# A change to a kernel

A Trainium2 kernel in raw Bass. Each change is traced through the code before it is run; then its result is given, and at the end why.

## The inputs

From the reference program:

~~~python
kernel_name = 'mk_xattn_ffn_d2_seqx_r8_7f0c51'
~~~

The reference program's inputs, by name, type and shape:

~~~text
x: float32 [32, 128, 128]
ctx_1024: float32 [32, 77, 128]
mask_1x1xSxS2_ik0: int32 [1, 1, 128, 77]
L0_xattn_wq: float32 [1024, 128]
L0_xattn_wk: float32 [256, 128]
L0_xattn_wv: float32 [256, 128]
L0_xattn_wo: float32 [128, 1024]
L0_xattn_q_norm_w: float32 [64]
L0_xattn_k_norm_w: float32 [64]
L0_ffn_wg: float32 [8, 128]
L0_ffn_w1: float32 [8, 256, 128]
L0_ffn_w3: float32 [8, 256, 128]
L0_ffn_w2: float32 [8, 128, 256]
L1_xattn_w_q: float32 [128, 128]
L1_xattn_w_k: float32 [128, 128]
L1_xattn_w_v: float32 [128, 128]
L1_xattn_w_o: float32 [128, 128]
L1_ffn_wqkv: float32 [2, 128, 1536]
L1_ffn_q_scale: float32 [2, 64]
L1_ffn_k_scale: float32 [2, 64]
L1_ffn_wo: float32 [2, 512, 128]
L1_ffn_ln_g: float32 [2, 128]
L1_ffn_ln_b: float32 [2, 128]
L1_ffn_w1: float32 [2, 128, 682]
L1_ffn_b1: float32 [2, 682]
L1_ffn_w2: float32 [2, 341, 128]
L1_ffn_b2: float32 [2, 128]
~~~

## The kernel

This version passes the check below. Parts that the changes do not touch are left out, as marked.

~~~python
from contextlib import ExitStack
import numpy as np
import concourse.bass as bass
from concourse import mybir
F32 = mybir.dt.float32
F32R = mybir.dt.float32r
BF16 = mybir.dt.bfloat16
I32 = mybir.dt.int32
U32 = mybir.dt.uint32
ALU = mybir.AluOpType
ACT = mybir.ActivationFunctionType
AX = mybir.AxisListType
NB = 32
T = 128
D = 128
SK = 77
# ... lines 17 to 19 left out
H1, DH1 = 16, 8
DEPTH, HL, DL = 2, 8, 64
WINDOW = 64
HID = int(D * 4 * 2 / 3)
# ... lines 24 to 31 left out
SEG = 2
# ... lines 33 to 35 left out
NT = TB * 2 + NE
# ... lines 37 to 40 left out
        self.i, self.phase, self.n, self.unroll, self.part = i, phase, n, unroll, part
        self.static = type(i) is int
    def b(self, lag):
        if self.static and not 0 <= self.i - lag < self.n:
            return None
        return self.i - lag
    def m(self, lag, size):
        return (self.phase - lag) % size
    def seen(self, lag):
        return not self.static or self.i >= lag
    def upto(self, lag, base=0):
        last = min(self.i - lag, self.n - 1) if self.static else self.i - lag
        return last + base + 1
def pipeline(eng, n, lags, unroll, body, parts=None, between=None, first_step=0, last_step=None, until=None):
    assert lags % unroll == 0 and (n - lags) % unroll == 0
    ends = (parts or []) + [n if until is None else until]
    for i in range(first_step, lags):
        body(It(i, i % unroll, n, unroll, 0))
    for part, end in enumerate(ends):
        first = lags if part == 0 else ends[part - 1]
        assert (end - first) % unroll == 0
        if part > 0 and between is not None:
            between(part - 1)
        with eng.Fori(first, end - unroll + 1, unroll) as r:
            for u in range(unroll):
                body(It(r + u, u, n, unroll, part))
    for i in range(ends[-1], n + lags if last_step is None else last_step):
        body(It(i, i % unroll, n, unroll, len(ends) - 1))
    if between is not None and last_step is None:
        between(len(ends) - 1)
def step(n, unroll, body, i, *of):
    body(It(i, i % unroll, n, unroll, 0 if i < n else 1), *of)
def past(b):
    return type(b) is not int or b >= 0
def nth(n, j, k):
    return (n - 1) * k + j
def count(b, j=1, k=1, base=0):
    return (b + base) * k + j
def program(nc, out, x_in, ctx_in, mask_in, wq0_in, wkv0_in, wo0_in, nrm0_in, wg_in, w1e_in, w3e_in, w2e_in,
            l1_in, wqkv_in, qks_in, wol_in, lng_in, w1l_in, b1l_in, w2l_in,
            ident_in, band_in, rot_in, keyi_in, head_in):
    with ExitStack() as ctx:
# ... lines 83 to 86 left out
        def at(name, shape, dt=F32):
            size = 2 if dt == BF16 else 4
            for n in shape[1:]:
                size *= n
            t = nc.alloc_sbuf_tensor_at(name, shape, dt, offset=room[0])
            room[0] += (size + 31) // 32 * 32
            assert room[0] <= nc.sbuf_usable_end, name
            return t
        R = [ctx.enter_context(nc.psum_tensor(f"slot{i}", [128, 2, 512], F32)) for i in range(4)]
# ... lines 96 to 102 left out
        ident = at("ident", [128, 128])
# ... lines 104 to 108 left out
        onesz = at("onesz", [128, 4, 4, DH1])
# ... lines 110 to 170 left out
        stage = at("stage", [128, 2, 2048])
# ... lines 172 to 195 left out
        w1l = [[at(f"w1l{l}{p}", [128, 2 * HID], F32R) for p in "hl"] for l in range(DEPTH)]
# ... lines 197 to 223 left out
        a["pT"] = at("a_pT", [128, 16, 128])
        a["oT"] = at("a_oT", [128, 2, 8, 128])
        room[0] = ctx_end
        c_ = {}
        c_["yg"] = at("c_yg", [128, 4, 2, 128])
        c_["gi"] = at("c_gi", [128, 4, 2], U32)
        c_["xn"] = at("ac_xn", [128, 2, 128])
        c_["xT"] = at("c_xT", [128, 2, 128])
        c_["c"] = at("c_c", [128, 4, SK])
        c_["qT"] = [at(f"c_qT{p}", [128, 2, 128], F32R) for p in "hl"]
# ... lines 234 to 244 stand in the diff
        Z = at("Z", [128, NB, D])
        d = {}
        after_start = room[0]
        d["p"] = at("d_p", [128, 2, 8, 128])
        d["pT"] = at("d_pT", [128, 8, 128])
# ... lines 250 to 284 left out
        def S(name):
            if name not in made:
                made[name] = sem(name)
            return made[name]
        def load(e):
# ... lines 290 to 293 left out
            e.dma_start(stage[:, 0, 0:1024], wq0_in).then_inc(S("stage0_in"), 16)
            e.dma_start(stage[:, 1, 0:512], wkv0_in).then_inc(S("stage1_in"), 16)
            e.dma_start(X[:, 0:NB // 2, :], x_in[:, 0:half].rearrange("p (b d) -> p b d", d=D)).then_inc(S("x0_in"), 16)
            for dst, src in ((ident, ident_in), (band, band_in), (mask, mask_in), (nrm0, nrm0_in), (wg, wg_in)):
# ... lines 298 to 305 left out
            for n, src in enumerate((w1e_in, w3e_in)):
                e.wait_ge(S("split"), n + 1)
                e.dma_start(stage[:, n, :], src).then_inc(S(f"stage{n}_in"), 16)
# ... lines 309 to 312 left out
        def split_act(e):
            for n, (dst, w) in enumerate(((wq0[0][:], 1024), (wkv0[0][:], 512))):
                e.wait_ge(S(f"stage{n}_in"), 16)
                e.activation(dst, stage[:, n, 0:w], ACT.Copy).then_inc(S("high"), 1)
            e.wait_ge(S("const_in"), 16 * N_CONST)
            e.activation(identb[:], ident[:], ACT.Copy).then_inc(S("high"), 1)
            for k in range(4):
                e.activation(bandb[:, k, :], band[:], ACT.Copy).then_inc(S("high"), 1)
        def half_of_experts(w, n):
            return w[:, :, INTER * n:INTER * n + INTER]
        def staged_experts(n):
            return stage[:, n, :].rearrange("p (a b) -> p a b", b=INTER)
        def split_expert_act(e, n):
            e.wait_ge(S(f"stage{n}_in"), 32)
            e.activation(half_of_experts(w13[0], n), staged_experts(n), ACT.Copy).then_inc(S("high"), 1)
        def split_expert_dve(e, n):
            e.wait_ge(S("high"), 7 + n + 1)
            e.tensor_tensor(half_of_experts(w13[1], n), staged_experts(n), half_of_experts(w13[0], n).bitcast(F32),
                            ALU.subtract).then_inc(S("split"), 1)
        def split_dve(e):
# ... lines 333 to 337 left out
            e.memset(onesz[:], 0.0).then_inc(S("const"), 1)
            e.memset(a["kb"][:], 0.0).then_inc(S("const"), 1)
            for n, ((hi, lo), w) in enumerate(((wq0, 1024), (wkv0, 512))):
                e.wait_ge(S("high"), n + 1)
                e.tensor_tensor(lo[:], stage[:, n, 0:w], hi[:].bitcast(F32), ALU.subtract).then_inc(S("split"), 1)
# ... lines 343 to 349 left out
            for j in range(4):
                e.memset(onesz[:, j, j, :], 1.0).then_inc(S("c_const"), 1)
# ... lines 352 to 378 left out
        def apart(e):
            e.sem_inc(S("apart"), 1)
# ... lines 381 to 386 left out
        def after_half(it):
            return it.phase if it.part == 1 and not (it.static and it.i >= NB) else None
        def a_tensor(e):
            e.wait_ge(S("split"), 2)
            e.wait_ge(S("const"), 4)
            e.wait_ge(S("counted"), 9)
            def router(it):
# ... lines 394 to 411 left out
                if b5 is not None:
# ... lines 413 to 415 left out
                    e.transpose(R[0][:, 0, 0:128], r_["xn"][:, it.m(5, 8), :], ident[:]).then_inc(S("r_p"), 1)
# ... lines 417 to 438 left out
            def values(it, between=None):
                b = it.b(3)
                if b is not None:
                    if it.seen(1):
                        e.wait_ge(S("ac_v"), it.upto(1))
# ... lines 444 to 448 left out
                    e.wait_ge(S("ac_pTa"), count(b))
                    e.wait_ge(S("ac_pTb"), count(b))
# ... lines 451 to 458 left out
                    mm.then_inc(S("ac_PV"), 1)
# ... lines 460 to 477 left out
            def body(it):
                b = it.b(2)
                if b is not None:
                    if it.seen(4):
                        e.wait_ge(S("ac_oTe"), it.upto(4))
                    if it.static:
                        if it.seen(2):
                            e.wait_ge(S("ac_v"), it.upto(2))
# ... lines 486 to 517 left out
                if b is not None:
                    e.wait_ge(S("a_qTe"), count(b))
                    e.wait_ge(S("a_kTe"), count(b))
                    for half, slot in ((0, 2), (1, 3)):
                        if half == 0:
                            if it.seen(3):
                                e.wait_ge(S("ac_pTa"), it.upto(3))
                        else:
                            if it.seen(3):
                                e.wait_ge(S("ac_pTb"), it.upto(3))
# ... lines 528 to 538 left out
                if b is not None:
                    e.wait_ge(S("ac_xn"), count(b))
                    e.transpose(R[0][:, 1, 384:512], a["xn"][:, it.m(0, 2), :], ident[:]).then_inc(S("ac_xTp"), 1)
# ... lines 542 to 578 left out
        def a_scalar(e):
            def body(it):
                b = it.b(2)
                if b is not None:
                    e.wait_ge(S("a_qT"), count(b))
                    e.activation(a["qT"][:].rearrange("p (a c) t -> p a (c t)", a=2), R[1][:], ACT.Copy).then_inc(S("a_qTe"), 1)
# ... lines 585 to 597 left out
                if b is not None:
                    e.wait_ge(S("ac_PTa"), count(b))
                    e.activation(a["pT"][0:SK, 0:8, :].rearrange("p (a c) t -> p a (c t)", a=2), R[2][0:SK, :, :], ACT.Copy)\
                        .then_inc(S("ac_pTa"), 1)
                b = it.b(1)
                if b is not None:
                    if past(b - 1):
                        e.wait_ge(S("a_k"), count(b - 1, 2, 2))
                    e.activation(a["kr"][0:SK, :], R[1][0:SK, 0, 0:256], ACT.Copy).then_inc(S("a_ev"), 1)
                    e.activation(a["v"][0:SK, it.m(1, 4), :], R[1][0:SK, 0, 256:512], ACT.Copy).then_inc(S("ac_v"), 1)
                    if past(b - 1):
                        e.wait_ge(S("a_qT"), count(b - 1))
                    e.activation(a["q"][:].rearrange("p (a b) -> p a b", a=2), R[0][:], ACT.Copy).then_inc(S("a_ev"), 1)
# ... lines 611 to 617 left out
                if b is not None:
                    e.wait_ge(S("ac_PV"), count(b))
# ... lines 620 to 637 left out
        def exponentials(e, t, slot, half, nbank, nk, done, scale=None, head=lambda h: h):
# ... lines 639 to 649 left out
        def a_vector(e):
# ... lines 651 to 779 left out
            def second_half(it):
                b = it.b(3)
                if b is not None:
                    e.wait_ge(S("ac_PTb"), count(b))
                    e.tensor_copy(a["pT"][0:SK, 8:16, :].rearrange("p (a c) t -> p a (c t)", a=2), R[3][0:SK, :, :])\
                        .then_inc(S("ac_pTb"), 1)
# ... lines 786 to 930 left out
        def a_pool(e):
            e.wait_ge(S("ctx_in"), 16)
            def body(it):
                if it.static and it.i == 7:
                    e.wait_ge(S("cleared0"), 16)
                b = it.b(1)
                if b is not None:
                    e.wait_ge(S("a_var"), count(b, 2, 4))
                    e.tensor_tensor(a["rk"][0:SK, :], a["vvk"][0:SK, :], nhalf[0:SK, 0:4], ALU.pow).then_inc(S("a_k"), 1)
                    e.wait_ge(S("a_ev"), count(b, 3, 4))
                    e.wait_ge(S("a_k"), count(b, 1, 2))
                    if past(b - 1):
                        e.wait_ge(S("a_pj"), count(b - 1, 3, 3))
                    e.tensor_tensor(a["kn"][0:SK, :, :, :],
                                    a["kr"][0:SK, :].rearrange("p (h d) -> p h d", d=DH0).unsqueeze(2).to_broadcast([SK, 4, 2, DH0]),
                                    a["rk"][0:SK, :].unsqueeze(2).unsqueeze(3).to_broadcast([SK, 4, 2, DH0]),
                                    ALU.mult).then_inc(S("a_k"), 1)
                if it.static and 1 <= it.i < NB // ST:
                    first_roots(e, it.i)
                b = it.b(0)
                if b is not None:
                    split_context(e, a, it, b)
                scatter(e, it)
                b = it.b(2)
                if b is not None:
                    e.wait_ge(S("a_sum"), count(b, 2, 4))
                    normalize(e, a, slice(0, 8), SK).then_inc(S("ac_na"), 1)
                b = it.b(2)
                if b is not None:
                    e.wait_ge(S("a_sum"), count(b, 4, 4))
                    normalize(e, a, slice(8, 16), SK).then_inc(S("ac_nb"), 1)
                b = it.b(4)
                if b is not None:
                    e.wait_ge(S("ac_ve"), count(b))
                    root(e, b).then_inc(S("ac_rs"), 1)
                b = it.b(1)
                if b is not None:
                    e.wait_ge(S("a_var"), count(b, 4, 4))
                    if past(b - 2):
                        e.wait_ge(S("ac_expb"), count(b - 2))
                    e.tensor_tensor(a["rq"][:, it.m(1, 2), :], a["vvq"][:], nhalf[:, 0:16], ALU.pow).then_inc(S("a_rq"), 1)
# ... lines 972 to 974 left out
            pipeline(e, NB, 16, 8, body, [A_PART], cleared)
        def split_context(e, t, it, b):
            m = it.m(0, 4)
            if past(it.i - 4):
# ... lines 979 to 981 left out
            apart(e)
            e.tensor_tensor(t["c"][1][:, m:m + 1, :], rows(ctx_sb, b), t["c"][0][:, m:m + 1, :].bitcast(F32),
                            ALU.subtract).then_inc(S("ac_cl"), 1)
        LAST = SEG * NT - 1
        def first_batch(it, lag, upto=0):
            return it.static and 0 <= it.i - lag <= upto
        def tile_bank(it):
            return bank(it.m(0, 2)) if not it.static else bank(1) if it.i < HEAD else bank(0)
        def b_tensor(e):
            t = g_
            expert_of = [e.alloc_register(f"expert_of{j}") for j in range(8)]
            def body(it):
                b = it.b(0)
                if b is not None:
                    m = it.m(0, 4)
                    if first_batch(it, 0):
                        e.wait_ge(S("ac_xl"), count(NB - 1))
                        e.wait_ge(S("a_kTe"), count(NB - 1))
                        e.wait_ge(S("split"), 4)
                    elif it.static:
# ... lines 1002 to 1005 left out
                    e.transpose(tile_bank(it)[:, 0:128], t["x"][:, m, :], ident[:]).then_inc(S("b_T1"), 1)
                b = it.b(1)
                if b is not None:
# ... lines 1009 to 1012 left out
                    if past(b - 2):
# ... lines 1014 to 1020 left out
                if b is not None:
                    q = it.m(2, 2)
                    if past(b - 2):
                        e.wait_ge(S("b_gT"), count(b - 2))
                    else:
                        e.wait_ge(S("ac_pTa"), count(NB - 1))
                    e.wait_ge(S("b_g"), count(b))
                    for c in range(2):
                        mm = e.transpose(bank(4 + q)[:, 128 * c:128 * c + 128], t["g"][:, q, 128 * c:128 * c + 128], ident[:])
                    mm.then_inc(S("b_T2"), 1)
                b = it.b(3)
                if b is not None:
                    q = it.m(3, 2)
                    k = e.snap(expert_of[it.m(3, 8)], min_val=0, max_val=NE - 1)
                    if past(b - 2):
                        e.wait_ge(S("b_ye"), count(b - 2))
                    else:
                        e.wait_ge(S("ac_pTb"), count(NB - 1))
# ... lines 1039 to 1042 left out
                    mm.then_inc(S("b_Y"), 1)
            return body
        def b_scalar(e):
            t = g_
            def body(it):
                b = it.b(0)
                if b is not None:
                    q = it.m(0, 2)
                    e.wait_ge(S("b_T1"), count(b))
                    if past(b - 2):
                        e.wait_ge(S("b_H"), count(b - 2))
                    e.activation(t["xT"][0][:, q, :], tile_bank(it)[:, 0:128], ACT.Copy).then_inc(S("b_xh"), 1)
                b = it.b(1)
                if b is not None:
                    q = it.m(1, 2)
                    e.wait_ge(S("b_H"), count(b))
                    e.activation(t["s"][:, q, :], bank(2 + q)[:, 0:INTER], ACT.Silu).then_inc(S("b_sil"), 1)
                b = it.b(2)
                if b is not None:
                    q = it.m(2, 2)
                    if past(b - 2):
                        e.wait_ge(S("b_Y"), count(b - 2))
                    e.wait_ge(S("b_T2"), count(b))
                    e.activation(t["gT"][:, q, :, :].rearrange("p a b -> p (a b)"), bank(4 + q)[:, 0:256], ACT.Copy).then_inc(S("b_gT"), 1)
            return body
        def b_vector(e):
            t = g_
            def body(it):
                b = it.b(0)
                if b is not None:
                    q = it.m(0, 2)
                    e.wait_ge(S("b_xh"), count(b))
                    e.tensor_tensor(t["xT"][1][:, q, :], tile_bank(it)[:, 0:128], t["xT"][0][:, q, :].bitcast(F32), ALU.subtract)\
                        .then_inc(S("b_xl"), 1)
                b = it.b(1)
                if b is not None:
                    q = it.m(1, 2)
                    if past(b - 2):
                        e.wait_ge(S("b_T2"), count(b - 2))
                    e.wait_ge(S("b_sil"), count(b))
                    e.tensor_tensor(t["g"][:, q, :], bank(2 + q)[:, INTER:2 * INTER], t["s"][:, q, :], ALU.mult).then_inc(S("b_g"), 1)
                b = it.b(3)
                if b is not None:
                    m = it.m(3, 4)
                    e.wait_ge(S("b_Y"), count(b))
                    if past(b - 4):
                        e.wait_ge(S(f"b_out{m // 2}"), 4 * (b - m))
                    e.tensor_copy(t["y"][:, m, :], bank(6 + m % 2)[:, 0:128]).then_inc(S("b_ye"), 1)
            return body
        def b_sync(e):
            t = g_
            read_at = [e.alloc_register(f"read_at{j}") for j in range(4)]
            def body(it):
                b = it.b(0)
                if b is not None:
                    m = it.m(0, 4)
                    if m == 0:
                        e.load(read_at, table["read"][0:1, bass.ds(b, 4)])
                    k = e.snap(read_at[m], min_val=0, max_val=NE * ROOM)
                    if past(b - 4):
                        e.wait_ge(S("b_T1"), count(b - 4))
                    e.dma_start(t["x"][:, m, :], xs[min(it.part, 1)][bass.ds(k, 128), :]).then_inc(S(f"b_x{m}"), 16)
                b = it.b(8)
                if b is not None and it.m(8, 2) == 1:
                    m = it.m(8, 4)
                    e.wait_ge(S("b_ye"), count(b))
                    h = b // NT if it.static else it.part // 2
                    e.dma_start(ys[h][bass.ds((b - 1 - NT * h) * 128, 256), :].rearrange("(k p) d -> p k d", p=128),
                                t["y"][:, m - 1:m + 1, :]).then_inc(S(f"b_out{m // 2}"), 16)
# ... lines 1112 to 1116 left out
            def between(part):
                if part == 0:
                    routed(1)
            routed(0)
            pipeline(e, SEG * NT, 8, 4, body, [NT, NT + 8], between)
        d_weights = ((0, slice(0, 1536), wqkv[0], 48), (1, slice(0, 1536), wqkv[1], 48),
                     (0, slice(0, 2 * HID), w1l[0], 64), (0, slice(2 * HID, 4 * HID), w1l[1], 64))
        def split_layers_act(e, n):
            half, cols, (hi, _), value = d_weights[n]
            e.wait_ge(S(f"stage{half}_in"), value)
            e.activation(hi[:], stage[:, half, cols], ACT.Copy).then_inc(S("high"), 1)
        def split_layers_dve(e, n):
# ... lines 1129 to 1134 stand in the diff
                if it.static and it.i == 2:
                    e.wait_ge(S("b_xl"), LAST + 1 - TAIL)
                    e.wait_ge(S("c_const"), 5)
                if it.static and it.i == 3:
                    e.wait_ge(S("b_xl"), LAST + 1)
                if it.static and it.i == 4:
                    e.wait_ge(S("b_gT"), LAST + 1)
# ... lines 1142 to 1147 stand in the diff
                        if half == 0:
                            if it.seen(6):
                                e.wait_ge(S("ac_pTb"), it.upto(6, NB))
                        else:
# ... lines 1152 to 1160 stand in the diff
                        e.wait_ge(S("c_sp"), count(b, 1, 3))
                        e.wait_ge(S("c_sp"), count(b, 3, 3))
                        if half == 0:
                            if it.seen(5):
                                e.wait_ge(S("ac_expa"), it.upto(5, NB))
                        else:
# ... lines 1167 to 1171 left out
                        for n, (w, x) in enumerate(((1, 0), (0, 1), (0, 0))):
# ... lines 1173 to 1189 left out
                    if it.seen(6):
                        e.wait_ge(S("ac_oTe"), it.upto(6, NB))
                    if it.seen(3):
                        e.wait_ge(S("ac_xh"), it.upto(3, NB))
                    if it.seen(7):
                        e.wait_ge(S("ac_add"), it.upto(7, NB))
# ... lines 1196 to 1211 stand in the diff
                    e.wait_ge(S("ac_xn"), count(b, base=NB))
                    e.transpose(R[0][:, 1, 128:256], t["xn"][:, it.m(2, 2), :], ident[:]).then_inc(S("ac_xTp"), 1)
                b = it.b(6)
                if b is not None:
                    e.wait_ge(S("ac_oTe"), count(b, base=NB))
                    e.matmul(R[0][:, 1, 256:384], t["oT"][:, it.m(6, 2), :], l1[:, 3, :], start=True, stop=True)\
                        .then_inc(S("ac_wo"), 1)
            return body
        def c_scalar(e):
            t = c_
            def body(it):
                if it.static and it.i == 3:
                    e.wait_ge(S("c_const"), 5)
                b = it.b(5)
# ... lines 1226 to 1233 stand in the diff
                    e.wait_ge(S("ac_mxa"), count(b, base=NB))
                    exponentials(e, p, 2, 0, 4, SK, S("ac_expa"))
                b = it.b(3)
                if b is not None:
# ... lines 1238 to 1245 stand in the diff
                    e.wait_ge(S("ac_mxb"), count(b, base=NB))
                    exponentials(e, p, 3, 1, 4, SK, S("ac_expb"))
            return body
        def c_vector(e):
            t = c_
# ... lines 1251 to 1256 left out
            def body(it):
# ... lines 1258 to 1266 left out
                if b is not None:
# ... lines 1268 to 1275 left out
                    apart(e)
                    e.bn_stats(st[:, 1, :], rows(X, b)).then_inc(S("c_st"), 1)
                    e.wait_ge(S("c_st"), count(b, 1, 3))
                    apart(e)
# ... lines 1280 to 1283 left out
                if b is not None:
                    e.wait_ge(S("ac_v"), count(b, base=NB))
                    e.scalar_tensor_tensor(out=t["qT"][1][:, it.m(3, 2), :], in0=R[0][:, 0, 0:128], scalar=float(DH1) ** -0.5,
# ... lines 1287 to 1299 left out
                elif b0 is not None:
                    e.wait_ge(S("ac_xTp"), count(b0, base=NB))
                elif b3 is not None:
                    e.wait_ge(S("ac_PV"), count(b3, base=NB))
                if b3 is not None:
                    e.wait_ge(S("ac_PV"), count(b3, base=NB))
# ... lines 1306 to 1313 left out
                if b4 is not None:
                    e.wait_ge(S("ac_add"), count(b4, base=NB))
                    apart(e)
# ... lines 1317 to 1323 left out
        def c_pool(e):
            e.wait_ge(S("ac_add"), count(NB - 1))
            e.wait_ge(S("r_w"), 11)
            e.memset(c_["vz"][:], 0.0).then_inc(S("c_const"), 1)
# ... lines 1328 to 1332 left out
            def second_half(part):
                if part == 0:
                    for m in range(2):
                        e.wait_ge(S(f"b_out{m}"), 16 * SEG * NT // 4)
            def body(it):
                b = it.b(0)
                if b is not None:
                    m = it.m(0, 4)
                    if past(b - 4):
                        e.wait_ge(S("c_mix"), count(b - 4, 2, 2))
                    apart(e)
                    e.tensor_copy(c_["gi"][:, m, :], r_["pos"][:, bass.ds(b, 1), :].rearrange("p a b -> p (a b)")).then_inc(S("c_gi"), 1)
                    e.wait_ge(S("c_gi"), count(b))
                    apart(e)
                    for k in range(2):
                        e.indirect_dma_start(c_["yg"][:, m, k, :], None, ys[it.part][:, :],
                                             bass.IndirectOffsetOnAxis(ap=c_["gi"][:, m, k:k + 1], axis=0)).then_inc(S(f"r_sc{m}"), 16)
                b = it.b(1)
                if b is not None:
                    e.wait_ge(S("c_st"), count(b, 3, 3))
                    root(e, b).then_inc(S("c_rs"), 1)
                b = it.b(2)
                if b is not None:
                    m = it.m(2, 4)
                    if past(it.i - 6):
                        e.wait_ge(S("c_proj"), count(it.i - 6))
                    apart(e)
                    e.tensor_copy(c_["c"][:, m:m + 1, :], rows(ctx_sb, b)).then_inc(S("ac_ch"), 1)
                b = it.b(6)
                if b is not None:
# ... lines 1363 to 1374 stand in the diff
            return R[2][:, 0, 128:256] if first_batch(it, 1) else R[1][:, 1, 128:256]
        def slot_free(e, l, n):
            if l == 0:
                if n == 0:
                    e.wait_ge(S("ac_add"), count(NB - 1, base=NB))
                    e.wait_ge(S("c_sp"), count(NB - 1, 3, 3))
                else:
                    e.wait_ge(S(("ac_pTb", "ac_expa", "ac_expb")[n - 1]), count(NB - 1, base=NB))
# ... lines 1383 to 1388 left out
        def da_tensor(e, l):
            t, B = d, NB * l
            def body(it):
                if it.static and it.i == 0 and l == 0:
                    e.wait_ge(S("split"), 8)
                    e.wait_ge(S("d_con"), 7)
                b = it.b(4)
                if b is not None:
# ... lines 1397 to 1399 left out
                    for c in range(8):
                        mm = e.transpose(R[2][:, c // 4, 128 * (c % 4):128 * (c % 4) + 128],
                                         t["A"][:, it.m(4, 2), 128 * c:128 * c + 128], ident[:])
                    mm.then_inc(S("d_qkTp"), 1)
                b = it.b(5)
                if b is not None:
# ... lines 1406 to 1408 left out
                    for c in range(8):
                        mm = e.transpose(R[3][:, c // 4, 128 * (c % 4):128 * (c % 4) + 128], t["p"][:, it.m(5, 2), c, :], ident[:])
                    mm.then_inc(S("d_PT"), 1)
                b = it.b(1)
                if b is not None:
                    if first_batch(it, 1):
                        slot_free(e, l, 2)
                    if first_batch(it, 2):
# ... lines 1417 to 1420 left out
                    e.transpose(z_bank(it), t["z"][:, it.m(1, 4), :], ident[:]).then_inc(S("d_zT"), 1)
                b = it.b(2)
                if b is not None:
                    if first_batch(it, 2):
# ... lines 1425 to 1442 left out
                if b is not None:
# ... lines 1444 to 1448 left out
                    for c in range(4):
                        mm = e.transpose(R[1][:, 1, 128 * c:128 * c + 128], t["on"][:, it.m(6, 2), 128 * c:128 * c + 128], ident[:])
                    mm.then_inc(S("d_OT"), 1)
                b = it.b(5)
                if b is not None:
                    e.wait_ge(S("d_pT"), count(b, base=B))
                    for h in range(HL):
                        mm = e.matmul(R[3][:, h // 4, 65 * (h % 4):65 * (h % 4) + 65], t["pT"][:, 4 * (h % 2) + h // 2, :],
# ... lines 1457 to 1459 left out
                if b is not None:
                    x = [x[:, it.m(1, 2), :] for x in t["hT"]]
                    if first_batch(it, 2):
                        slot_free(e, l, 0)
                    elif past(b - 1):
# ... lines 1465 to 1476 left out
        def da_scalar(e, l):
            t, B = d, NB * l
            def body(it):
                b = it.b(4)
                if b is not None:
                    e.wait_ge(S("d_qkTp"), count(b, base=B))
                    e.activation(t["qT"][:].rearrange("p (a c) t -> p a (c t)", a=2), R[2][:], ACT.Copy).then_inc(S("d_qkT"), 1)
                b = it.b(1)
                if b is not None:
                    e.wait_ge(S("d_zT"), count(b, base=B))
                    e.activation(t["hT"][0][:, it.m(1, 2), :], z_bank(it), ACT.Copy).then_inc(S("d_hh"), 1)
                b = it.b(5)
                if b is not None:
                    e.wait_ge(S("d_PT"), count(b, base=B))
                    e.activation(t["pT"][:].rearrange("p (a c) t -> p a (c t)", a=2), R[3][:], ACT.Copy).then_inc(S("d_pT"), 1)
                b = it.b(2)
                if b is not None:
                    e.wait_ge(S("d_vp"), count(b, base=B))
                    if past(b - 4):
                        e.wait_ge(S("d_PV"), count(b - 4, base=B))
                    e.activation(t["v1"][:, it.m(2, 4), :, 0:DL], R[1][:, 0, :].rearrange("p (a b) -> p a b", b=DL), ACT.Copy)\
                        .then_inc(S("d_v"), 1)
                b = it.b(6)
                if b is not None:
                    e.wait_ge(S("d_OT"), count(b, base=B))
                    e.activation(t["oT"][:].rearrange("p c t -> p (c t)"), R[1][:, 1, :], ACT.Copy).then_inc(S("d_oTe"), 1)
# ... lines 1503 to 1508 left out
                if b is not None:
                    e.wait_ge(S("d_qkp"), count(b, base=B))
                    if past(b - 1):
                        e.wait_ge(S("d_rot"), count(b - 1, 2, 3, base=B))
                    elif l > 0:
# ... lines 1514 to 1520 left out
        def da_vector(e, l):
            t, B = d, NB * l
            def measured(b, m):
                if b is not None:
                    e.wait_ge(S(f"d_h2_{m}"), 8 * (b + B) + 32 - 8 * m)
                    apart(e)
# ... lines 1527 to 1585 left out
                    e.tensor_tensor(t["on"][:, it.m(5, 2), :].rearrange("p (a j k) -> p a j k", a=2, j=4), o[:, :, :, 0:64],
                                    rc.unsqueeze(3).to_broadcast([128, 2, 4, 64]), ALU.mult).then_inc(S("d_div"), 1)
# ... lines 1588 to 1609 left out
            def body(it):
                b = it.b(2)
                if b is not None:
                    p = it.m(2, 2)
                    e.wait_ge(S("d_rot"), count(b, 1, 3, base=B))
                    e.tensor_tensor(t["A"][:, p, :], t["A"][:, p, :], t["B"][:, p, :], ALU.add).then_inc(S("d_key"), 1)
                    e.wait_ge(S("d_rot"), count(b, 3, 3, base=B))
                    if past(b - 4):
                        e.wait_ge(S("d_exp"), count(b - 4, base=B))
                    e.tensor_tensor(t["r"][:, it.m(2, 4), :], t["vv"][:, p, :], nhalf[:, 0:16], ALU.pow).then_inc(S("d_key"), 1)
                    e.wait_ge(S("d_key"), count(b, 2, 3, base=B))
                    A = t["A"][:, p, 512:1024].rearrange("p (h d) -> p h d", d=DL)
                    e.tensor_tensor(A, A, t["r"][:, it.m(2, 4), 8:16].unsqueeze(2).to_broadcast([128, HL, DL]), ALU.mult)\
                        .then_inc(S("d_key"), 1)
                b = it.b(7)
                if b is not None:
                    e.wait_ge(S("ac_ve"), count(b, base=B + 2 * NB))
                    root(e, b).then_inc(S("ac_rs"), 1)
# ... lines 1628 to 1632 left out
            def body(it):
                if it.static and l > 0 and it.i in (0, 4, 6):
                    e.wait_ge(S("f_add"), count((0, 1, NG - 1)[(0, 4, 6).index(it.i)]))
                b = it.b(0)
                if b is not None:
                    m = it.m(0, 4)
                    if l == 0:
                        e.wait_ge(S("d_zn"), count(b))
                        apart(e)
                    if it.seen(4):
                        e.wait_ge(S("d_zT"), it.upto(4, B))
                        apart(e)
                    e.dma_start(d["z"][:, m:m + 1, 0:64], Z[:, bass.ds(b, 1), 0:64]).then_inc(S(f"d_z_{m}"), 16)
                    e.dma_start(d["z"][1:128, m:m + 1, 64:128], Z[0:127, bass.ds(b, 1), 64:128]).then_inc(S(f"d_z_{m}"), 16)
                b = it.b(6)
                if b is not None:
                    s = S(f"d_h2_{it.m(6, 4)}")
                    e.wait_ge(S("d_add"), count(b, base=B))
                    e.dma_start(H2[:, bass.ds(b, 1), 0:64], Z[:, bass.ds(b, 1), 0:64]).then_inc(s, 16)
                    e.dma_start(H2[1:128, bass.ds(b, 1), 64:128], Z[0:127, bass.ds(b, 1), 64:128]).then_inc(s, 16)
# ... lines 1653 to 1655 left out
        def df_tensor(e, l):
            t, B = f, NG * l
            last = NB * l + NB - 1
            def body(it, parts=range(3), turn=0):
                for c in parts:
# ... lines 1661 to 1681 left out
                    if b is not None and c == 0:
                        if past(b - 1):
                            e.wait_ge(S("f_add"), count(b - 1, base=B))
                        if first_batch(it, 2):
# ... lines 1686 to 1695 left out
                    if b is not None and c == turn:
                        if past(b - 1):
                            e.wait_ge(S("f_hn"), count(b - 1, base=B))
                        if first_batch(it, 0):
# ... lines 1700 to 1702 left out
                        for j in range(GB):
                            mm = e.transpose(R[0][:, 1, 128 * j:128 * j + 128], t["xn"][:, j, :], ident[:])
                        mm.then_inc(S("f_xT"), 1)
            return body
        def df_scalar(e, l):
            t, B = f, NG * l
            def body(it, parts=range(3)):
                for c in parts:
                    n = HC[c]
                    b = it.b(1)
                    if b is not None:
                        e.wait_ge(S("f_g"), count(b, c + 1, 3, base=B))
                        if past(b - 1):
                            e.wait_ge(S("f_gt"), count(b - 1, c + 1, 3, base=B))
                        e.activation(t["gl"][c][0:n, :], hidden(c)[0:n, 1, :], ACT.Gelu, bias=b1l[0:n, l, 3 + c:4 + c])\
                            .then_inc(S("f_gl"), 1)
                    b = it.b(0)
                    if b is not None and c == 1:
                        e.wait_ge(S("f_hn"), count(b, base=B))
                        e.activation(t["hs"][0][:, it.m(0, 2), :], t["hn"][:, it.m(0, 2), :], ACT.Copy).then_inc(S("f_hi"), 1)
            return body
        def df_vector(e, l):
            t, B = f, NG * l
            def body(it, parts=range(3)):
                for c in parts:
# ... lines 1728 to 1739 left out
                    if b is not None and c == 0 and not first_batch(it, 0):
# ... lines 1741 to 1775 left out
        def b_into_c(e, unroll, tiles, c):
            n = SEG * NT
            pipeline(e, n, HEAD, unroll, tiles, first_step=HEAD, until=n - TAIL, last_step=n - TAIL)
# ... lines 1779 to 1789 left out
        def c_into_d(e, c, d, parts=None, between=None, first_step=0):
            pipeline(e, NB, 8, 4, c, parts, between, first_step=first_step, last_step=NB + 3)
# ... lines 1792 to 1798 left out
        def d_into_f(e, d, f, split=False):
            pipeline(e, NB, 8, 4, d, first_step=3, last_step=NB + 2)
# ... lines 1801 to 1804 left out
            if split:
# ... lines 1806 to 1812 left out
        def f_into_d(e, f, d):
            pipeline(e, NG, 4, 2, f, first_step=2, last_step=NG + 1)
# ... lines 1815 to 1819 left out
        def from_b_on(e, unroll, tiles, c, d, f, split=False, split_layers=None):
# ... lines 1821 to 1823 left out
            else:
                c_into_d(e, c, d[0], SPLITS, lambda part: split_layers(e, part), first_step=4)
            d_into_f(e, d[0], f[0], split)
            f_into_d(e, f[0], d[1])
            d_into_f(e, d[1], f[1], split)
            pipeline(e, NG, 4, 2, f[1], first_step=2)
        def df_sync(e):
            def body(it):
                b = it.b(2)
                if b is not None:
                    m = it.m(2, 2)
                    e.wait_ge(S("f_o"), count(b))
                    e.dma_start(out[:, bass.ds(b * 512, 512)], f["o"][:, m, :]).then_inc(S(f"out{m}"), 16)
            pipeline(e, NG, 4, 2, body)
            for m in range(2):
                e.wait_ge(S(f"out{m}"), 16 * NG // 2)
        block = ctx.enter_context(nc.Block())
        @block.sync
# ... lines 1842 to 1848 stand in the diff
        @block.scalar
        def _(act):
            split_act(act)
            tiles = a_scalar(act)
            from_b_on(act, 4, tiles, c_scalar(act), [da_scalar(act, l) for l in range(DEPTH)], [df_scalar(act, l) for l in range(DEPTH)],
                      split_layers=split_layers_act)
# ... lines 1855 to 1861 left out
        def _(pool):
# ... lines 1863 to 1867 left out
            pipeline(pool, NB, 8, 4, steps_of_d[0], first_step=3)
            pipeline(pool, NB, 8, 4, steps_of_d[1])
        @block.tensor
        def _(pe):
            tiles = a_tensor(pe)
            from_b_on(pe, 8, tiles, c_tensor(pe), [da_tensor(pe, l) for l in range(DEPTH)], [df_tensor(pe, l) for l in range(DEPTH)], split=True)
def lay_out(i):
# ... lines 1875 to 1894 left out
    a["w1l"] = i["L1_ffn_w1"].transpose(1, 0, 2).reshape(D, DEPTH * 2 * HID)
    b1 = np.zeros((128, DEPTH, 6), np.float32)
    w2 = np.zeros((128, DEPTH, 3, D), np.float32)
    for c, n in enumerate(HC):
        for half in range(2):
            b1[:n, :, 3 * half + c] = i["L1_ffn_b1"][:, half * HID + 128 * c:half * HID + 128 * c + n].T
# ... lines 1901 to 1905 left out
def constants():
    c = {}
    c["ident"] = np.eye(128, dtype=np.float32)
    t = np.arange(T)
    c["band"] = np.where((t[:, None] < t[None, :]) | (t[:, None] > t[None, :] + WINDOW), BAND, 0.0).astype(np.float32)
    half = np.arange(0, DL, 2, dtype=np.float32)
    freqs = (t.astype(np.float32)[:, None] * (1.0 / np.float32(10000.0) ** (half / DL)).astype(np.float32)[None]).astype(np.float64)
    base = (half + 0.4 * DL) / (1.4 * DL)
# ... lines 1914 to 1920 left out
    c["head"] = (np.arange(128)[:, None] // DH1 % 4 == np.arange(4)[None]).astype(np.float32)
# ... lines 1922 to 1936 left out
~~~

## The check

Each version is built for the chip and then run in the instruction-level simulator with its race detector on. The run must end, and the outputs must be finite and agree with the reference within bounds. A version can fail by a data race, a semaphore race, a deadlock, NaN or inf, wrong values, a read of memory that it has not written, or a refusal by the build. The simulator fills memory that was never written with NaN and refuses most reads of bytes that still belong to an earlier tile.

## Change 1, to the kernel above

~~~diff
--- before.py
+++ after.py
@@ -234,11 +234,13 @@
         c_["kh"] = at("c_kh", [128, SK], F32R)
         c_["kl"] = at("c_kl", [128, SK])
         c_["kb"] = [at(f"c_kb{p}", [128, 2, 4, SK], F32R) for p in "hl"]
-        c_["vz"] = at("c_vz", [128, 4, 4, 4 * 40])
+        c_["v"] = at("c_v", [128, 4, 128])
+        c_["vz"] = at("c_vz", [128, 4, 3, 128])
+        c_["ones"] = at("c_ones", [128, 3, 4 * DH1])
         c_["nm"] = at("c_nm", [128, 16])
         c_["p"] = at("c_p", [128, 2, 16, SK])
         c_["rcT"] = at("c_rcT", [128, 128])
-        c_["pT"] = at("c_pT", [128, 16, 128])
+        c_["pT"] = at("c_pT", [128, 12, 128])
         c_["oT"] = at("c_oT", [128, 2, 128])
         late = room[0]
         room[0] = weights_end
@@ -1129,6 +1131,37 @@
             half, cols, (hi, lo), _ = d_weights[n]
             e.wait_ge(S("high"), 9 + n + 1)
             e.tensor_tensor(lo[:], stage[:, half, cols], hi[:].bitcast(F32), ALU.subtract).then_inc(S("split"), 1)
+        CHUNK = (128, 4 * SK - 128 - SK, SK)
+        PIECES = ((0, 0, 0, 0, SK), (1, 0, 0, SK, 128 - SK), (1, 128 - SK, 1, 0, 2 * SK - 128),
+                  (2, 0, 1, 2 * SK - 128, SK), (3, 0, 2, 0, SK))
+        LAID = 16 * len(PIECES)
+        def values_of_group(m, c, g):
+            return c_["vz"][0:CHUNK[c], m, c, :].rearrange("p (q g) -> p g q", g=4)[:, g, :]
+        def c_sync(e):
+            t = c_
+            e.wait_ge(S("c_const"), 5)
+            for j, key, c, row, n in PIECES:
+                e.dma_start(t["ones"][row:row + n, c, :], onesz[key:key + n, j, :, :].rearrange("p a b -> p (a b)"))\
+                    .then_inc(S("c_laid"), 16)
+            def body(it):
+                b = it.b(3)
+                if b is not None:
+                    m = it.m(3, 4)
+                    e.wait_ge(S("ac_v"), count(b, base=NB))
+                    if past(it.i - 4):
+                        e.wait_ge(S("ac_PV"), count(it.i - 4, base=NB))
+                    for j, key, c, row, n in PIECES:
+                        e.dma_start(t["vz"][row:row + n, m, c, 32 * j:32 * j + 32], t["v"][key:key + n, m, 32 * j:32 * j + 32])\
+                            .then_inc(S("c_laid"), 16)
+            def load_d(part):
+                if part == 0:
+                    e.wait_ge(S("b_Y"), LAST + 1)
+                    e.dma_start(stage[:, 0, 0:1536], wqkv_in[:, 0:1536]).then_inc(S("stage0_in"), 16)
+                    e.dma_start(stage[:, 1, 0:1536], wqkv_in[:, 1536:3072]).then_inc(S("stage1_in"), 16)
+                elif part == 1:
+                    e.wait_ge(S("split"), 5)
+                    e.dma_start(stage[:, 0, 0:4 * HID], w1l_in).then_inc(S("stage0_in"), 16)
+            pipeline(e, NB, 8, 4, body, [12, 16], load_d)
         def c_tensor(e):
             t = c_
             def body(it):
@@ -1142,6 +1175,7 @@
                     e.wait_ge(S("b_ye"), LAST + 1)
                 if it.static and it.i == 5:
                     e.wait_ge(S("b_g"), LAST + 1)
+                    e.wait_ge(S("c_laid"), LAID)
                 for half, slot in ((0, 2), (1, 3)):
                     b = it.b(5)
                     if b is not None:
@@ -1152,9 +1186,12 @@
                             if it.seen(5):
                                 e.wait_ge(S("ac_pTa"), it.upto(5, NB))
                         e.wait_ge(S(("ac_expa", "ac_expb")[half]), count(b, base=NB))
-                        for k in range(8):
-                            mm = e.transpose(R[1][0:SK, k // 4, 128 * (k % 4):128 * (k % 4) + 128],
-                                             t["p"][:, it.m(5, 2), 8 * half + k, :], ident[:])
+                        p = t["p"][:, it.m(5, 2), :, :].rearrange("p a b -> p (a b)")
+                        for k in range(2):
+                            o = 4 * SK * (2 * half + k)
+                            for c, n in enumerate(CHUNK):
+                                mm = e.transpose(R[1][0:n, k, 128 * c:128 * c + 128], p[:, o:o + n], ident[:])
+                                o += n
                         mm.then_inc(S(("ac_PTa", "ac_PTb")[half]), 1)
                     b = it.b(4)
                     if b is not None:
@@ -1196,16 +1233,18 @@
                 b = it.b(5)
                 if b is not None:
                     e.wait_ge(S("ac_pTb"), count(b, base=NB))
-                    for j in range(4):
+                    m = it.m(5, 4)
+                    e.wait_ge(S("c_laid"), LAID * b + 2 * LAID)
+                    for c, n in enumerate(CHUNK):
                         for g in range(4):
                             mm = e.matmul(R[0][32 * g:32 * g + 32, 1, 0:128],
-                                          t["vz"][0:SK, it.m(5, 4), g, 32 * j:32 * j + 32], t["pT"][0:SK, 4 * g + j, :],
-                                          start=(j == 0), stop=(j == 3))
-                    for j in range(4):
+                                          values_of_group(m, c, g), t["pT"][0:n, 3 * g + c, :],
+                                          start=(c == 0), stop=(c == 2))
+                    for c, n in enumerate(CHUNK):
                         for g in range(4):
                             mm = e.matmul(R[0][32 * g:32 * g + 32, 1, 384:512],
-                                          onesz[0:SK, j, :, :].rearrange("p a b -> p (a b)"), t["pT"][0:SK, 4 * g + j, :],
-                                          start=(j == 0), stop=(j == 3))
+                                          t["ones"][0:n, c, :], t["pT"][0:n, 3 * g + c, :],
+                                          start=(c == 0), stop=(c == 2))
                     mm.then_inc(S("ac_PV"), 1)
                 b = it.b(2)
                 if b is not None:
@@ -1226,8 +1265,8 @@
                 if b is not None:
                     for half in range(2):
                         e.wait_ge(S(("ac_PTa", "ac_PTb")[half]), count(b, base=NB))
-                        e.activation(t["pT"][0:SK, 8 * half:8 * half + 8, :].rearrange("p (a c) t -> p a (c t)", a=2),
-                                     R[1][0:SK, :, :], ACT.Copy).then_inc(S(("ac_pTa", "ac_pTb")[half]), 1)
+                        e.activation(t["pT"][:, 6 * half:6 * half + 6, :].rearrange("p (a c) t -> p a (c t)", a=2),
+                                     R[1][:, :, 0:384], ACT.Copy).then_inc(S(("ac_pTa", "ac_pTb")[half]), 1)
                 b = it.b(4)
                 if b is not None:
                     p = {"p": t["p"][:, it.m(4, 2), :, :], "nm": t["nm"]}
@@ -1238,8 +1277,8 @@
                     e.wait_ge(S("c_proj"), count(b))
                     e.activation(t["qT"][0][:, it.m(3, 2), :], R[0][:, 0, 0:128], ACT.Copy, scale=float(DH1) ** -0.5)
                     e.activation(t["kh"][:], R[0][:, 0, 128:128 + SK], ACT.Copy)
-                    vz = t["vz"][0:SK, it.m(3, 4), :, :].rearrange("p g (j k) -> p g j k", k=32 + DH1)[:, :, :, 0:DH1]
-                    e.activation(vz, R[0][0:SK, 0, 256:384].rearrange("p (g j k) -> p g j k", g=4, k=DH1), ACT.Copy)\
+                    v = t["v"][0:SK, it.m(3, 4), :].rearrange("p (j k g) -> p g j k", j=4, g=4)
+                    e.activation(v, R[0][0:SK, 0, 256:384].rearrange("p (g j k) -> p g j k", g=4, k=DH1), ACT.Copy)\
                         .then_inc(S("ac_v"), 1)
                 b = it.b(4)
                 if b is not None:
@@ -1363,12 +1402,6 @@
                     e.wait_ge(S("ac_ve"), count(b, base=NB))
                     root(e, b).then_inc(S("ac_rs"), 1)
             return body, [NBS], second_half
-        def load_d(e):
-            e.wait_ge(S("b_Y"), LAST + 1)
-            e.dma_start(stage[:, 0, 0:1536], wqkv_in[:, 0:1536]).then_inc(S("stage0_in"), 16)
-            e.dma_start(stage[:, 1, 0:1536], wqkv_in[:, 1536:3072]).then_inc(S("stage1_in"), 16)
-            e.wait_ge(S("split"), 5)
-            e.dma_start(stage[:, 0, 0:4 * HID], w1l_in).then_inc(S("stage0_in"), 16)
         def qk_slot(it, lag):
             return R[2] if first_batch(it, lag) else R[0]
         def z_bank(it):
@@ -1842,7 +1875,7 @@
         def _(sync):
             load(sync)
             b_sync(sync)
-            load_d(sync)
+            c_sync(sync)
             for l in range(DEPTH):
                 da_sync(sync, l)
             df_sync(sync)
~~~

### Trace

1. The diff, hunk by hunk.
 - Buffers: `c_["vz"]` goes from [128,4,4,160] to [128,4,3,128]. `c_["v"]` [128,4,128] and `c_["ones"]` [128,3,32] are new. `c_["pT"]` goes from 16 to 12 blocks.
 - New `c_sync`: five `ones` DMAs, then five DMAs per batch from `v` to `vz`, all on semaphore `c_laid`. The old `load_d` becomes its `between`.
 - `c_tensor`: a wait for `c_laid` >= LAID at step 5; transposes in chunks of 128, 103 and 77 rows into R[1]; PV matmuls over three chunks with a `c_laid` wait.
 - `c_scalar`: `pT` is copied from R[1][:, :, 0:384] on all partitions, and `v` is written in a permuted column order.
 - The sync block calls `c_sync` in place of `load_d`.

2. Space. `vz` was 10240 bytes per partition; `v` 2048 + `vz` 6144 + `ones` 384 is 8576. `pT` drops from 8192 to 6144. The region shrinks, so no sum is needed against the end of SBUF.

3. Do the pieces tile the 308 rows of a group? CHUNK = (128, 308-128-77 = 103, 77). Head j=0 takes chunk 0 rows 0..76. j=1 takes chunk 0 rows 77..127 (51 keys) and chunk 1 rows 0..25 (26 keys from key 51). j=2 takes chunk 1 rows 26..102, and j=3 takes chunk 2 rows 0..76. All 308 are covered once.

4. Is the permutation consistent? `v` uses "(j k g)", so column 32j+4k+g holds the value of (g, j, k). Each piece copies columns 32j..32j+31. `values_of_group` reads "(q g)" at g, where q = 8j+k. Output row 32g+8j+k is the old head layout. `ones` row r of head j holds `onesz[..., j]`, one in columns 8j..8j+7, which gives the matching sums. Transposes start at o = 308·(2·half+k); `pT` index 6·half+3k+c equals 3g+c. The values agree.

5. Are bytes read before they are written? Columns of other heads in a `vz` row come from pool's `e.memset(c_["vz"][:], 0.0)`, which raises `c_const`; sync waits `c_const` >= 5 before any DMA. The DMA reads `v` rows 0..76, all written before `ac_v`. The scalar now reads R[1] rows that this transpose does not write, 103..127 of chunk 1 and 77..127 of chunk 2. The first phase read `R[1][:]` in full as query transposes, so those cells hold old finite data, and the matmuls take only `[0:n]`. This closes.

6. Are the PSUM groups sound? The 32-row outputs at 32g lie in four quadrants, each started at c=0. The second set starts in the same bank after the first set has finished; the Trainium skill's PSUM page says `first_mm` clears bits, not data, so the finished sums survive.

7. Is slot reuse ordered? For `vz`, batch b is i-3 and the wait is `count(it.i - 4, base=NB)`, which is PV of batch b-1, stricter than the slot needs. For `v`, the scalar overwrites slot m for b+4 after `c_proj(b+4)`, which PE reaches after PV(b), and PV(b) waited for the DMAs. `pT` is overwritten only after `ac_PTa(b)`, which follows PV(b-1) on PE.

8. Can `c_laid` be met by the wrong DMAs between batches? PV of batch b waits `LAID * b + 2 * LAID`: 160 for b=0, 240 for b=1, 1360 for b=15, 2640 for b=31. The increments up to that value are `ones` plus batches 0..b. Batch b+1 is issued only after `ac_PV` of batch b, which follows this wait. Every increment in the count is then needed, and nothing later can be in flight. The suspicion dies for these waits.

9. What about the other wait, `e.wait_ge(S("c_laid"), LAID)` at i == 5? LAID = 16·5 = 80, meant for the five `ones` DMAs. Sync issues them and does not wait. For i=3, b=0: `past(it.i - 4)` is past(-1), false, so the only gate on batch 0 is `ac_v` of batch 0. The scalar raises that at its step 3, and its gate `c_proj` of batch 0 comes from PE work ahead of PE's step 5. Nothing makes batch 0's five DMAs follow the wait of 80 or the landing of `ones`. Up to ten DMAs with 160 increments can be in flight while PE tests for 80, and a mix such as four `ones` DMAs and one of batch 0 meets it.

10. Does queue order save step 9? The DMA page of the Trainium skill says completion is not FIFO per issuing engine, and that two DMAs in flight on one semaphore can let a count pass early. So the wait of 80 has no fixed set of increments. The data stay safe, because PV(0) then waits 160, and `ones` is first read there. The ambiguity of the semaphore remains.

11. Can the moved loads hang? `between(0)` runs before sync step 12, after batch 8 was issued, which needs PV(7), in PE step 12 and after scalar step 12. `split_layers_act(0)` waits `stage0_in` >= 48 at the first boundary of SPLITS. A boundary at 12 would close a cycle; one at 16 would not. `between(1)` needs batch 12, hence PV(11) at step 16, so the third boundary must lie above 16. SPLITS stands in left-out lines and is not guessed at. The parts [12,16] satisfy the unroll assertions, and the waits `b_Y` and `split` >= 5 moved with the loads.

12. Does the hand-over to the next phase hang? Sync's last batch 31 needs PV(30), PE step 35, before `da_sync` starts. PE needs the first `d_z` only from the next phase's step 1. No cycle shows in the printed lines.

13. Weighing. Layout, slot reuse and per-batch counts close. The fault that the printed lines support is the wait for 80 at step 5, open to batch 0's unordered increments: a semaphore race in form, though harmless to values. It is less certain whether the detector objects to a wait that a later total covers. A hang from SPLITS is possible but unsupported. If the version passes, the riskiest access is PE's read of `vz`, closed by `LAID * b + 2 * LAID` with the `ac_PV` wait. The forecast is a semaphore race on `c_laid`.

Verdict before the run: it fails with a semaphore race (chance of passing: 40 in 100).

### Result

The version failed with a semaphore race.

~~~text
SemaphoreRace: PE (I-16279) waits for semaphore $129 c_laid >= 80, which can be met by SP (I-554) (incremented it to 16), SP (I-555) (incremented it to 32), SP (I-556) (incremented it to 48), SP (I-557) (incremented it to 64), SP (I-558) (incremented it to 80) and also by SP (I-557) (incremented it to 64), SP (I-558) (incremented it to 80), SP (I-560) (incremented it to 96), SP (I-561) (incremented it to 112), SP (I-562) (incremented it to 128): on hardware the wait may pass after either.
~~~

## Trying a fix

Step 9 found it: PE's `c_laid >= 80` is the added `LAID` wait, I-554 to I-558 lay `ones`, and I-560 to I-562 belong to batch 0, unordered with that wait. PV's own 160 already covers all ten DMAs before `ones` is read, so the early wait goes.

~~~diff
--- before.py
+++ after.py
@@ -1176,5 +1176,4 @@
                 if it.static and it.i == 5:
                     e.wait_ge(S("b_g"), LAST + 1)
-                    e.wait_ge(S("c_laid"), LAID)
                 for half, slot in ((0, 2), (1, 3)):
                     b = it.b(5)
~~~

PE's first wait on `c_laid` is now 160 at PV of batch 0, exactly five `ones` DMAs and five of batch 0. Batch 1's DMAs follow `ac_PV` of batch 0, hence that wait, and later batches repeat this. No space or count changes. The remaining risk is a hang that the race hid, if the left-out `SPLITS` has a boundary too early for `load_d`; nothing printed shows one. Chance of passing: 83 in 100.

The patched version deadlocked.

~~~text
DeadlockException: Deadlock detected!
simulate(): machine quiescent with 7 timeline(s) still parked — deadlock:
  Core 0: ACT waits for SP, SP waits for PE, PE waits for ACT.
  The program has branches, so an instruction said to be still to come may never run.
  Core 0: ACT is stuck at I-2518 (Activation, kernel.py:1129): stage0_in (Sem100) is 32 and must be >= 48. SP I-629 (DMACopy, kernel.py:1159) would add 16, but comes 7 instructions after I-621, where SP is stuck; 1 more instruction would add to it.
  Core 0: SP is stuck at I-621 (DMACopy, kernel.py:1154): ac_PV (Sem131) is 39 and must be >= 40. PE I-16602 (Matmult, kernel.py:1244) adds 1 on each pass of its loop, and PE is stuck in that loop at I-16540; 8 more instructions would add to it.
[cut]
~~~

### A second try, on top of the first

The first fault is gone; the run now shows a hang that it hid. SP at I-621 needs `ac_PV` 40, 39 reached: this is batch 8's wait for PV of batch 7, in PE's step 12. ACT, at I-2518, waits for `stage0_in` 48, at 32, in `split_layers_act(0)`, so the first left-out `SPLITS` boundary is likely 12. The load that adds 16, I-629, stands in `between` ahead of SP's step 12, behind that very wait; PE needs ACT's step 12. The added `load_d` at part 0 closes the cycle. The message is cut after SP. Both `wqkv` loads must precede SP's step 11. The loop's parts allow nothing between 8 and 12, so the start of `c_sync` serves, where `b_sync` has already waited for the last `b_ye`.

~~~diff
--- before.py
+++ after.py
@@ -1140,4 +1140,7 @@
         def c_sync(e):
             t = c_
+            e.wait_ge(S("b_Y"), LAST + 1)
+            e.dma_start(stage[:, 0, 0:1536], wqkv_in[:, 0:1536]).then_inc(S("stage0_in"), 16)
+            e.dma_start(stage[:, 1, 0:1536], wqkv_in[:, 1536:3072]).then_inc(S("stage1_in"), 16)
             e.wait_ge(S("c_const"), 5)
             for j, key, c, row, n in PIECES:
@@ -1155,9 +1158,5 @@
                             .then_inc(S("c_laid"), 16)
             def load_d(part):
-                if part == 0:
-                    e.wait_ge(S("b_Y"), LAST + 1)
-                    e.dma_start(stage[:, 0, 0:1536], wqkv_in[:, 0:1536]).then_inc(S("stage0_in"), 16)
-                    e.dma_start(stage[:, 1, 0:1536], wqkv_in[:, 1536:3072]).then_inc(S("stage1_in"), 16)
-                elif part == 1:
+                if part == 1:
                     e.wait_ge(S("split"), 5)
                     e.dma_start(stage[:, 0, 0:4 * HID], w1l_in).then_inc(S("stage0_in"), 16)
~~~

`stage0_in` and `stage1_in` reach 48 without any `ac_PV`, so ACT passes its first two boundaries. The `w1l` load, ahead of SP's step 16, follows PV of batch 11, hence ACT's step 16; the third boundary is likely 20 or later, so no cycle returns. Order and counts on both semaphores stay as before. What remains is the hand-over to `da_sync`, whose interleaving is left out, or another fault hidden behind this hang. Chance of passing: 84 in 100.

The patched version passed the check.

The run confirms that the two `wqkv` loads ahead of the loop end the hang, and that dropping the 80 wait ends the race. "Both `wqkv` loads must precede SP's step 11" is too strong: only the first must, since ACT needs the second at its second boundary. The `SPLITS` boundaries stand in left-out lines: the first was inferred from the message, and the others were assumed to come later. The patch cures the hang and gives up issuing these loads inside the loop. The patched version was not run on a chip.

## Why change 1 failed

A wait for at least a count that includes DMAs in flight is safe only if every increment outside that count is ordered after the wait or after the increments counted. The DMA page of the Trainium skill gives the ground: completion is not FIFO per issuing engine, and DMAs in flight on one semaphore can let a count pass early. Before the change ACT wrote `vz` itself, so no such semaphore existed.

By the code the race alone would leave a chip's values right: `ones` and `vz` are first read after `LAID * b + 2 * LAID`, which counts every DMA up to batch b. The second fault would still keep the run from ending (not run on a chip).

The second fault follows another rule: an engine must issue a load before it waits for work that lies, through other engines, behind that load. The old `load_d` had no wait on phase C's PV ahead of the `wqkv` loads.

The trace in hindsight. The forecast was right. Step 9 decided it, and step 10 supplied the ordering rule. Step 9's example of four `ones` DMAs and one of batch 0 differs from the message's two and three, but both make 80. The result settles step 13's doubt whether the detector objects to a wait that a later total covers: it does. Step 13 called a hang from `SPLITS` unsupported, but step 11 had named the cycle: a boundary at 12 closes it, and the first try's run hung in that way. The patched version issues the `wqkv` loads before the loop and leaves the `w1l` load ahead of step 16; it ends, which agrees with step 11's condition on the third boundary and with step 12.

To carry over. When one-time DMAs and per-batch DMAs share a semaphore, check every wait for the first group's total alone: either the second group is ordered after that wait or after the first group's increments, or the two groups get separate semaphores, or that wait goes and a later total covers both. When loads move into a loop, check that no wait ahead of them depends on work that some engine does only after it has waited for those loads.
